# A change to a kernel

A Trainium2 kernel in raw Bass. Each change is traced through the code before it is run; then its result is given, and at the end why.

## The inputs

From the reference program:

~~~python
kernel_name = 'mk_recurrent_d1_jaxref_r8_4da4af'
~~~

The reference program's inputs, by name, type and shape:

~~~text
L0_attn_x: float32 [8, 512, 128]
L0_attn_Wkqv: float32 [4, 128, 384]
L0_attn_Wm1: float32 [4, 128, 256]
L0_attn_bm1: float32 [4, 256]
L0_attn_Wm2: float32 [4, 128, 128]
L0_attn_bm2: float32 [4, 128]
L0_attn_gn_g: float32 [4, 128]
L0_attn_gn_b: float32 [4, 128]
L0_attn_Wf1: float32 [4, 128, 256]
L0_attn_bf1: float32 [4, 256]
L0_attn_Wf2: float32 [4, 256, 128]
L0_attn_bf2: float32 [4, 128]
L0_attn_ln_g: float32 [4, 128]
L0_attn_ln_b: float32 [4, 128]
L0_ffn_gate_w: float32 [128, 8]
L0_ffn_w1: float32 [8, 128, 512]
L0_ffn_b1: float32 [8, 512]
L0_ffn_w2: float32 [8, 512, 128]
L0_ffn_b2: float32 [8, 128]
~~~

## The kernel

This version passes the check below. Parts that the changes do not touch are left out, as marked.

~~~python
import concourse.bass as bass
from concourse import mybir
from contextlib import ExitStack
def retention_moe_kernel(nc, x, Wkqv, Wm1, bm1, Wm2, bm2, gn_g, gn_b, Wf1, bf1, Wf2, bf2, ln_g, ln_b,
                         gate_w, w1, b1, w2, b2, row_floor, out):
    f32 = mybir.dt.float32
    f32r = mybir.dt.float32r
    i32 = mybir.dt.int32
    u32 = mybir.dt.uint32
    ALU = mybir.AluOpType
    ACT = mybir.ActivationFunctionType
    AX = mybir.AxisListType.X
    B, S, D = x.shape
    L = Wkqv.shape[0]
    E, FF = w1.shape[0], w1.shape[2]
    P = 128
    C = S // P
    KF = FF // P
# ... lines 19 to 32 left out
    with ctx:
        def sb(name, shape, dt=f32):
            return ctx.enter_context(nc.sbuf_tensor(name, shape, dt))
        def sem(name):
            return ctx.enter_context(nc.semaphore(name))
        pair = ctx.enter_context(nc.psum_tensor("pair", [P, 2, 512], f32))
        bank = {k: ctx.enter_context(nc.psum_tensor(f"bank{k}", [P, 512], f32)) for k in range(2, 8)}
# ... lines 40 to 44 left out
        moe_w2 = sb("moe_w2", [P, E, KF, D])
# ... lines 46 to 49 left out
        all_f1 = sb("all_f1", [P, L, 2 * D])
        f1_parts = sb("f1_parts", [P, L, 2, 2 * D], f32r)
        all_f2 = sb("all_f2", [P, L, 2, D])
# ... lines 53 to 60 left out
        before = sb("before", [P, P])
# ... lines 62 to 71 left out
        uT_h = sb("uT_h", [P, S], f32r)
        uT_l = sb("uT_l", [P, S], f32r)
        y_h = sb("y_h", [P, S], f32r)
        y_l = sb("y_l", [P, S], f32r)
        gg_sb = sb("gg_sb", [P, S])
        th_sb = sb("th_sb", [P, S])
        y_sb = sb("y_sb", [P, 2, S])
        G_sb = sb("G_sb", [P, 2, S])
        zhat = sb("zhat", [P, 2, C, D])
        rs1 = sb("rs1", [P, C])
        rs2 = sb("rs2", [P, C])
        rs3 = sb("rs3", [P, C])
        ln_st = sb("ln_st", [P, 2, C, 6])
        ln_mv = sb("ln_mv", [P, 2, C, 2])
        ln_ve = sb("ln_ve", [P, 2, C])
        ln_rs = sb("ln_rs", [P, 2, C])
        ln_nb = sb("ln_nb", [P, 2, C])
        x_st = sb("x_st", [P, NT, 6])
        x_mv = sb("x_mv", [P, NT, 2])
        x_ve = sb("x_ve", [P, NT])
        x_rs = sb("x_rs", [P, NT])
        x_nb = sb("x_nb", [P, NT])
        gs_st = sb("gs_st", [P, 2, 6])
        gs_mv = sb("gs_mv", [P, 2])
        gs = sb("gs", [P, 2])
        gn_m = sb("gn_m", [P, 2])
        gn_nv = sb("gn_nv", [P, 1])
        gn_ve = sb("gn_ve", [P, 1])
        gn_rs = sb("gn_rs", [P, 1])
        gn_sc = sb("gn_sc", [P, 1])
        gn_d = sb("gn_d", [P, 1])
        gn_bi = sb("gn_bi", [P, 1])
        table_of = sb("table_of", [P, 4])
        eps_sb = sb("eps_sb", [P, 1])
# ... lines 106 to 111 stand in the diff
        rowsT = sb("rowsT", [P, NROWS])
        scratch = moe_w2[:, :, :, :].rearrange("p e k d -> p (e k d)")
        wkqv_sb = scratch[:, 0:3 * L * D].rearrange("p (l f) -> p l f", l=L)
        w_whole = [wkqv_sb[:, l, 0:2 * D] for l in range(L - 1)] + [last_w[:, :]]
        wm1_sb = scratch[:, 3 * L * D:5 * L * D].rearrange("p (l f) -> p l f", l=L)
        wT_sb = [scratch[:, (5 * L + 3 * i) * D:(5 * L + 3 * i + 3) * D] for i in range(2)]
        fill = scratch[:, (5 * L + 6) * D:(5 * L + 6) * D + H1]
        b1_rows = sb("b1_rows", [E * KF, P])
        fill_info = sb("fill_info", [P, TILES, 2])
        TE = NT * E
        r_lg = sb("r_lg", [P, NT, E])
        r_a = sb("r_a", [P, NT, E])
        r_c = sb("r_c", [P, NT, E])
        r_oh = sb("r_oh", [P, NT, E])
        r_tot = sb("r_tot", [P, E, NT])
        r_cum = sb("r_cum", [P, E, NT])
        r_mx = sb("r_mx", [P, NT])
        r_ix = sb("r_ix", [P, NT])
        weight = sb("weight", [P, NT])
        posf = sb("posf", [P, NT])
        pos = sb("pos", [P, NT], i32)
        iota_e = sb("iota_e", [P, E])
        tile_at = sb("tile_at", [P, TILES])
        r_prev = sb("r_prev", [P, E])
        r_n = sb("r_n", [P, E])
        r_nt = sb("r_nt", [P, E])
        r_end = sb("r_end", [P, E])
        r_base = sb("r_base", [P, E])
        r_sum = sb("r_sum", [P, NT])
        r_te = sb("r_te", [P, TILES, E])
        tile_ef = sb("tile_ef", [P, TILES])
        tile_e = sb("tile_e", [P, TILES], i32)
        xt = [sb(f"xt{i}", [P, D]) for i in range(RING)]
        yt = [sb(f"yt{i}", [P, D]) for i in range(RING)]
# ... lines 146 to 176 left out
        pe_z, pe_zT = sem("pe_z"), sem("pe_zT")
# ... lines 178 to 181 left out
        gn_chain, gn_var, gn_rstd, gn_affine = sem("gn_chain"), sem("gn_var"), sem("gn_rstd"), sem("gn_affine")
        gn_done, y_done, G_done = sem("gn_done"), sem("y_done"), sem("G_done")
# ... lines 184 to 197 left out
        gn_late, p_gl, p_nb = sem("gn_late"), sem("p_gl"), sem("p_nb")
# ... lines 199 to 206 left out
        def at(l, t, late, width, count):
            b, l = (t - late) % width, l + (t - late) // width
# ... lines 209 to 211 left out
        LB = L * B
# ... lines 213 to 232 left out
        def z_bank(n, half=None):
            return bank[(6 if half == 0 else 3) if n == LAST else {LAST - 1: 2}.get(n, 7)]
# ... lines 235 to 242 left out
        def xT_bank(b):
            return pair[:, b % 2, :] if b < L else bank[2 + b % 2][:, :]
# ... lines 245 to 248 left out
        def late(n, k):
            return divmod(n + k, B)
# ... lines 251 to 258 left out
        LAST = LB - 1
# ... lines 260 to 264 left out
        HALF = S // 2
        @block.sync
        def _(sp):
# ... lines 268 to 281 left out
            sp.dma_start(all_f1[:, :, :], Wf1.rearrange("l p f -> p l f")).then_inc(f1_in, 16)
# ... lines 283 to 285 left out
            sp.dma_start(all_f2[:, :, :, :].rearrange("p l k d -> p (l k) d"),
# ... lines 287 to 300 left out
            sp.dma_start(moe_w2[:, :, :, :].rearrange("p e k d -> p (e k) d"),
# ... lines 302 to 328 left out
            def store(b, tokens, finished):
                sp.wait_ge(dve_out, finished)
                sp.dma_start(out[b, tokens].rearrange("(c p) d -> p c d", p=P),
                             y_tok[:, b, tokens].rearrange("p (c d) -> p c d", d=D)).then_inc(out_stored, 16)
            store(B - 2, slice(0, S), 2)
            store(B - 1, slice(0, HALF), 3)
            store(B - 1, slice(HALF, S), 4)
# ... lines 336 to 338 left out
        def _(pool):
# ... lines 340 to 384 left out
            def split_f1(l):
                split(all_f1[:, l, :], f1_parts[:, l, 0, :], f1_parts[:, l, 1, :])
# ... lines 387 to 436 left out
            def store(b):
                if b == 0:
                    pool.wait_ge(out_seeded, 16)
                if b == AHEAD:
                    pool.wait_ge(p_gl, 4)
                elif b < ENDING_B:
                    pool.wait_ge(e_mul, SCALED.index(b) + 1)
                else:
                    pool.wait_ge(dve_out, 1)
                pool.dma_start(out[b].rearrange("(c p) d -> p c d", p=P),
                               y_tok[:, b, :].rearrange("p (c d) -> p c d", d=D), accum_op=ALU.add)\
                    .then_inc(out_done, 16)
# ... lines 449 to 473 left out
            def gn_pow(n):
                pool.wait_ge(gn_var, n + 1)
                pool.tensor_tensor(gn_rs[:, :], gn_ve[:, :], half_neg[:, 0:1], ALU.pow).then_inc(gn_rstd, 1)
# ... lines 477 to 491 left out
            def step(l, t):
# ... lines 493 to 504 left out
                if s >= 1:
                    gn_pow(s - 1)
                if first and t == 1:
                    offsets()
                scatter(l, t, 1)
                if s >= 2:
                    ln_pow(s - 2, s % B)
                scatter(l, t, 2)
                if B - 1 <= s < B + L - 2:
                    split_f1(s - B + 2)
            def tile_rows(l, t, place):
                j = turn(l, t, place)
                if j is None or j < TILE_LAG:
                    return
                i = j - TILE_LAG
                if i == 0:
                    pool.wait_ge(info_in, 16)
                pool.wait_ge(yt_done, i + 1)
                pool.tensor_scalar(yt[ring(i)][:, :], yt[ring(i)][:, :], slot_info[:, i, 1:2], None, ALU.mult)\
                    .then_inc(yt_weighed, 1)
                pool.wait_ge(yt_weighed, i + 1)
                pool.indirect_dma_start(y_rows[:, :],
                                        bass.IndirectOffsetOnAxis(ap=slot_info[:, i, 0:1].bitcast(i32), axis=0),
                                        yt[ring(i)][:, :], None).then_inc(yt_out[ring(i)], 16)
            def ending():
                scale(0)
                gn_pow(28)
                store(0)
                ln_pow(27, 3)
                ln_shifts(27)
                scale(1)
                store(1)
                scale(2)
                rows_scale(27)
                gn_pow(29)
# ... lines 540 to 557 stand in the diff
                if s == 0:
                    split_f1(0)
                    for l in range(1, L):
                        split_w(l)
                    choose_expert()
            ending()
        @block.scalar
        def _(act):
            act.dma_start(wkqv_sb, Wkqv.rearrange("l p f -> p l f")).then_inc(kqv_in, 16)
            act.dma_start(gate_sb[:, :], gate_w).then_inc(gate_in, 16)
            def normalised_inputs():
                for b in range(B + 1):
                    if b < B:
                        act.wait_ge(x_shift, b + 1)
                        for c in range(C - 1):
                            k = b * C + c
                            last = act.activation(xn[:, k, 0:D], x_sb[:, k, :], ACT.Identity, bias=x_nb[:, k:k + 1],
                                                  scale=x_rs[:, k:k + 1])
                        last.then_inc(xn_done, 1)
                    if b:
                        act.wait_ge(pe_xT, b)
                        act.activation(hT[:, b - 1, :], xT_bank(b - 1), ACT.Copy).then_inc(xT_done, 1)
                    if 1 <= b <= L:
                        act.wait_ge(pe_wT, b)
                        need(act, pe_prod, b - 2)
                        act.activation(wT_sb[(b - 1) % 2], bank[2 + (b - 1) % 2][:, 0:3 * D], ACT.Copy)\
                            .then_inc(wT_done, 1)
                    if b == L + 1:
                        queries(0, 0)
            def tile_gelu(j):
                if j is not None and 1 <= j <= TILES:
                    i = j - 1
                    act.wait_ge(pe_h, i + 1)
                    need(act, pe_y, i)
                    for k in range(KF):
                        last = act.activation(h_T[:, k * P:(k + 1) * P], bank[5][:, k * P:(k + 1) * P], ACT.Gelu,
# ... lines 594 to 607 left out
                if w and w[0] < ENDING:
                    n, b, _ = w
                    act.wait_ge(z_half, n + 1)
                    act.wait_ge(ln_shift, n + 1)
                    for c in range(C // 2, C):
                        last = act.activation(zhat[:, b % 2, c, :], bank[7][:, c * D:(c + 1) * D], ACT.Identity,
                                              bias=ln_nb[:, b % 2, c:c + 1], scale=ln_rs[:, b % 2, c:c + 1])
                    last.then_inc(z_done, 1)
            def late_turn_before(l, t):
                if turn(l, t, EARLY) is not None or l * B + t == 0:
                    return None
                return turn(l, t - 1, LATE) if t else turn(l - 1, B - 1, LATE)
            def silu(b):
                act.wait_ge(y_in[b], 16)
                act.activation(y_tok[:, b, :], y_tok[:, b, :], ACT.Silu).then_inc(e_silu, 1)
            def table(of, k):
                act.activation(table_of[:, k:k + 1], ones[:, 0:1], of)
            def gate_silu(n):
                act.wait_ge(pe_g, n + 1)
                act.wait_ge(act_done, n)
                column = R_BM1 + 2 * (n // B) + 1
                act.activation(th_sb[:, :], bank[3][:, :], ACT.Silu, bias=rowsT[:, column:column + 1]).then_inc(th_done, 1)
            def gelu(l, t):
                if w := at(l, t, 2, B, LB):
                    n, b, li = w
                    if n == 0:
                        act.wait_ge(fb_done, 1)
                    if n == B:
                        act.wait_ge(fb_done, 2)
                    for i, k in enumerate(halves(l, t)):
                        act.wait_ge(pe_f1, n * 2 + i + 1)
                        act.activation(G_sb[:, k, :], f1_bank(n, k)[:, :], ACT.Gelu,
                                       bias=all_par[:, li, F_B + k:F_B + k + 1]).then_inc(G_done, 1)
            def last_gelu(half):
# ... lines 642 to 648 stand in the diff
                act.wait_ge(gn_chain, gn_steps(n, 1))
                act.activation(gn_d[:, :], gn_m[:, 0:1], ACT.Identity, bias=all_par[:, L - 1, W2_B:W2_B + 1], scale=-1.0)\
                    .then_inc(gn_late, 1)
            def affine(n):
                act.wait_ge(gn_rstd, n + 1)
                act.wait_ge(y_done, n)
                act.activation(gn_sc[:, :], gn_rs[:, :], ACT.Copy, scale=all_par[:, L - 1, GN_G:GN_G + 1]).then_inc(gn_late, 1)
                act.wait_ge(gn_late, 2 * (n - NO_TILES + 1))
                act.activation(gn_bi[:, :], gn_d[:, :], ACT.Identity, bias=all_par[:, L - 1, GN_B:GN_B + 1],
                               scale=gn_sc[:, :]).then_inc(gn_affine, 1)
            def shifted(n, part):
                act.wait_ge(gn_affine, n + 1)
                act.activation(y_sb[:, n % 2, part], hT[:, n % B, part], ACT.Identity, bias=gn_bi[:, :]).then_inc(gn_done, 1)
            def last_deviation(half):
                chunks = slice(half * C // 2, (half + 1) * C // 2)
                act.wait_ge(const_late, 1)
                act.wait_ge(ln_var, LAST + half + 1)
                act.activation(ln_sd[:, chunks], ln_mv[:, LAST % 2, chunks, 1], ACT.Sqrt, bias=eps_sb[:, :])\
                    .then_inc(ln_dev, 1)
            def u_high(n):
                act.wait_ge(pe_uT, n + 1)
                act.activation(uT_h[:, :], bank[2][:, :], ACT.Copy).then_inc(uT_done, 1)
            def u_whole(n):
                act.wait_ge(pe_uT, n + 1)
                act.activation(uT_sb[:, :], bank[2][:, :], ACT.Copy).then_inc(uT_done, 1)
            def queries(l, t):
                if w := at(l, t, 0, B, LB):
                    act.wait_ge(pe_q, w[0] + 1)
                    act.activation(q_sb[:, :], pair[:, 0, :], ACT.Copy).then_inc(q_done, 1)
            def group_sums(n, li):
                act.wait_ge(pe_w2, n + 1)
                need(act, pe_gn, n)
                bias = all_par[:, li, W2_B:W2_B + 1]
# ... lines 682 to 690 left out
            def step(l, t):
# ... lines 692 to 712 left out
                gelu(l, t)
# ... lines 714 to 730 left out
                if s == NO_TILES:
                    silu(2)
                    return
                if first and 1 <= t < B - 1:
                    queries(l, t + 1)
                residual(l, t)
                if turn(l + (t + 1) // B, (t + 1) % B, EARLY) is not None:
                    tile_gelu(turn(l, t, LATE))
            def ending():
                queries(*late(30, 0))
                residual(*late(28, 1))
                gate(*late(29, 1))
                table(ACT.Gelu, 0)
                gelu(*late(28, 2))
                table(ACT.Silu, 1)
                group_sums(29, L - 1)
                u_whole(30)
                queries(*late(31, 0))
                layernorm(*late(27, 3))
                silu(7)
                silu(6)
                gate_silu(30)
                centre_shift(29)
                affine(29)
                silu(4)
                shifted(29, slice(0, S))
                silu(3)
                u_whole(31)
                group_sums(30, L - 1)
                gate_silu(31)
                table(ACT.Gelu, 2)
                layernorm(*late(28, 3))
                gelu(*late(29, 2))
# ... lines 764 to 774 stand in the diff
                last_deviation(0)
                last_deviation(1)
            normalised_inputs()
            steps(step, NO_TILES + 1)
            ending()
        @block.vector
        def _(dve):
            loaded = {}
            def ln_stats(k, chunks=range(C)):
                for c in chunks:
                    last = dve.bn_stats(ln_st[:, k % 2, c, :], z_bank(k, c // 2)[:, c * D:(c + 1) * D])
                last.then_inc(ln_chain, 1)
            def ln_moments(k):
                b = k % 2
                dve.wait_ge(ln_chain, 2 * k + 1)
                for c in range(C):
                    last = dve.bn_aggr(ln_mv[:, b, c, :], ln_st[:, b, c, :])
                last.then_inc(ln_chain, 1)
                dve.wait_ge(ln_chain, 2 * k + 2)
                dve.tensor_scalar(ln_ve[:, b, :], ln_mv[:, b, :, 1], EPS, None, ALU.add)\
                    .then_inc(ln_var, 1)
            def last_stats(half):
                dve.wait_ge(pe_z, LAST + half + 1)
                ln_stats(LAST, (2 * half, 2 * half + 1))
            def last_moments(half):
                dve.wait_ge(ln_chain, 2 * LAST + half + 1)
                for c in (2 * half, 2 * half + 1):
                    last = dve.bn_aggr(ln_mv[:, LAST % 2, c, :], ln_st[:, LAST % 2, c, :])
                last.then_inc(ln_var, 1)
            def last_rstd(half):
                chunks = slice(half * C // 2, (half + 1) * C // 2)
                dve.wait_ge(ln_dev, half + 1)
                dve.reciprocal(ln_rs[:, LAST % 2, chunks], ln_sd[:, chunks]).then_inc(ln_rstd_last, 1)
            def ln_shifts(k, b):
# ... lines 809 to 875 left out
            done = [0]
            def chain(inst):
                inst.then_inc(r_step, 1)
                done[0] += 1
                dve.wait_ge(r_step, done[0])
# ... lines 881 to 918 left out
            u_pair = pair[:, :, 0:2 * H1].rearrange("p k (c w) -> p k c w", c=2)
            def tokens(v, b):
                return v[:, b * C:(b + 1) * C, 0:D]
            def weigh(what, b):
                g, y = tokens(th_y, b), y_tok[:, b, :].rearrange("p (c d) -> p c d", c=C)
                k = WEIGHED.index((what, b))
                if k == 0:
                    dve.wait_ge(scattered, 16 * NT)
                if what == "scale":
                    dve.wait_ge(e_silu, SILU.index(b) + 1)
                    dve.tensor_tensor(g, y, all_lg[:, L - 1, :].unsqueeze(1).broadcast_to([P, C, D]), ALU.mult)\
                        .then_inc(e_gl, 1)
                if what == "bias":
                    dve.wait_ge(e_gl, WEIGHED.index(("scale", b)) + 1)
                    dve.tensor_tensor(y, y, all_lb[:, L - 1, :].unsqueeze(1).broadcast_to([P, C, D]), ALU.mult)\
                        .then_inc(e_gl, 1)
                if what == "x":
                    dve.wait_ge(e_gl, WEIGHED.index(("bias", b)) + 1)
                    dve.tensor_tensor(y, y, x_sb[:, b * C:(b + 1) * C, :], ALU.add).then_inc(e_gl, 1)
            def centre(n, chunks=range(C)):
# ... lines 939 to 941 left out
                if n == LAST:
                    dve.wait_ge(ln_var, LAST + 1 + chunks[0] // 2)
# ... lines 944 to 947 left out
            def finish(n, centred, chunks=range(C)):
# ... lines 949 to 953 left out
                if n < LAST:
# ... lines 955 to 961 left out
            def state_sums(n):
                dve.wait_ge(pe_S, n + 1)
                dve.tensor_copy(S_sb[:, 0, :], pair[:, 1, 0:H1]).then_inc(S_part, 1)
                for c in range(1, C - 1):
                    dve.wait_ge(S_part, n * (C - 2) + c)
                    dve.tensor_tensor(S_sb[:, c, :], pair[:, 1, c * H1:(c + 1) * H1], S_sb[:, c - 1, :], ALU.add)\
                        .then_inc(S_part if c < C - 2 else S_done, 1)
            def mask(n):
                dve.wait_ge(pe_A, n + 1)
                dve.tensor_tensor(A_sb[:, :, :], pair[:, 0, :].rearrange("p (c i) -> p c i", c=C),
# ... lines 972 to 977 left out
            def gated(n):
                if n < LAST - 1:
# ... lines 980 to 985 left out
                dve.scalar_tensor_tensor(gg_sb[:, :], bank[2][:, :], all_par[:, n // B, VAL_B:VAL_B + 1],
                                         gg_sb[:, :] if n < LAST - 1 else th_sb[:, :],
# ... lines 988 to 1011 left out
            def group_mean(n, k):
                dve.wait_ge(gs_chain, k + 2)
                if n == LAST:
# ... lines 1015 to 1020 left out
            def last_sum_stats(half):
                dve.wait_ge(pe_w2, LAST + half + 1)
                last = dve.bn_stats(gs_st[:, half, :], pair[:, half, 0:HALF])
                if half:
                    last.then_inc(gs_chain, 1)
            def last_group_sums():
# ... lines 1027 to 1029 left out
                group_mean(LAST, k)
            def last_y(half):
                part = slice(half * HALF, (half + 1) * HALF)
                dve.wait_ge(gn_done, LAST + half + 1)
                dve.scalar_tensor_tensor(y_sb[:, LAST % 2, part], pair[:, half, 0:HALF], gn_sc[:, :],
                                         y_sb[:, LAST % 2, part], ALU.mult, ALU.add).then_inc(y_done, 1)
# ... lines 1036 to 1043 left out
            def gn_moments(l, t):
                if w := at(l, t, 1, B, LB):
                    n, b, _ = w
                    dve.wait_ge(pe_gn, n + 1)
                    dve.tensor_copy(gn_m[:, 0:2], means_bank(n)[:, 0:2]).then_inc(gn_chain, 1)
                    dve.wait_ge(gn_chain, gn_steps(n, 1))
                    dve.scalar_tensor_tensor(gn_nv[:, :], gn_m[:, 0:1], gn_m[:, 0:1],
                                             gn_m[:, 1:2] if n < NO_TILES else means_bank(n)[:, 1:2],
                                             ALU.mult, ALU.subtract).then_inc(gn_chain, 1)
                    dve.wait_ge(gn_chain, gn_steps(n, 2))
                    dve.tensor_scalar(gn_ve[:, :], gn_nv[:, :], -1.0, EPS, ALU.mult, ALU.add).then_inc(gn_var, 1)
            def step(l, t):
# ... lines 1056 to 1094 left out
                for stage in ((gn_moments, z_stats, split_u) if first and 1 <= t < B - 1 else
                              (split_u, gn_moments, z_stats)):
# ... lines 1097 to 1101 left out
                    count_tiles()
                    gelu_bias()
                y_residual(l, t)
                if first and t == 1:
                    add_rank()
                if first and t == B - 2:
                    later_biases()
                tile_expert(l + (t + 1) // B, (t + 1) % B, EARLY)
                if not (first and 2 <= t < B - 1):
                    z_hat(l, t)
            def ending():
                gn_moments(*late(28, 1))
                split_u(*late(29, 0))
                gn_shift(*late(28, 1))
                state_sums(30)
                y_residual(*late(28, 1))
                mask(30)
                z_stats(*late(27, 2))
                z_moments(*late(27, 2))
                gate_tanh(29)
                gated(29)
                normalise_u(30)
                late_z_hat(27)
                weigh("scale", 5)
                gn_moments(*late(29, 1))
                state_sums(31)
                mask(31)
                weigh("scale", 6)
                weigh("scale", 7)
                gated(30)
                normalise_u(31)
                late_y(29)
                z_stats(*late(28, 2))
                z_moments(*late(28, 2))
# ... lines 1136 to 1159 stand in the diff
                finish(30, 2)
                last_stats(1)
                last_moments(1)
                last_rstd(0)
                centre(31, (0, 1))
                finish(31, 3, (0, 1))
                last_rstd(1)
                centre(31, (2, 3))
                finish(31, 4, (2, 3))
            def z_stats(l, t):
                if w := at(l, t, 2, B, LB):
                    dve.wait_ge(pe_z, w[0] + 1)
                    ln_stats(w[0])
            def z_moments(l, t):
                if w := at(l, t, 2, B, LB):
                    ln_moments(w[0])
            def gn_shift(l, t):
                if w := at(l, t, 1, B, LB):
                    n, b, li = w
                    dve.wait_ge(gn_rstd, n + 1)
                    dve.tensor_tensor(gn_sc[:, :], gn_rs[:, :], all_par[:, li, GN_G:GN_G + 1], ALU.mult)\
                        .then_inc(gn_chain, 1)
                    dve.tensor_tensor(gn_d[:, :], all_par[:, li, W2_B:W2_B + 1], gn_m[:, 0:1], ALU.subtract)\
                        .then_inc(gn_chain, 1)
                    dve.wait_ge(gn_chain, gn_steps(n + 1, 0))
                    dve.scalar_tensor_tensor(gn_bi[:, :], gn_d[:, :], gn_sc[:, :], all_par[:, li, GN_B:GN_B + 1],
                                             ALU.mult, ALU.add).then_inc(gn_affine, 1)
            def y_residual(l, t):
                if w := at(l, t, 1, B, LB):
                    n, b, _ = w
                    dve.wait_ge(gn_done, n + 1)
                    dve.tensor_tensor(y_sb[:, n % 2, :], y_sb[:, n % 2, :], hT[:, b, :], ALU.add).then_inc(y_done, 1)
            def z_hat(l, t):
# ... lines 1193 to 1233 left out
        def _(pe):
            mm = nc.tensor.matmul
            pe.wait_ge(const_made, 7)
            def weights_T(l):
                need(pe, wT_done, l - 1)
                for j, part in enumerate((1, 0, 2)):
                    last = pe.transpose(bank[2 + l % 2][:, j * D:(j + 1) * D],
                                        wkqv_sb[:, l, part * D:(part + 1) * D], ident[:, :])
                last.then_inc(pe_wT, 1)
            def products(l):
                pe.wait_ge(wT_done, l + 1)
                need(pe, prod_done, l - 1)
                dst, src = bank[4 + l % 2], wT_sb[l % 2]
                mm(dst[:, 0:D], src[:, 0:D], src[:, D:2 * D], start=True, stop=True)
                mm(dst[:, D:3 * D], src[:, 2 * D:3 * D], wm1_sb[:, l, :], start=True, stop=True).then_inc(pe_prod, 1)
            def logits(b):
                pe.wait_ge(xT_done, b + 1)
                for c in range(C):
                    k = b * C + c
                    last = mm(bank[7][:, k * E:(k + 1) * E], hT[:, b, c * P:(c + 1) * P], gate_sb[:, :],
                              start=True, stop=True)
                last.then_inc(pe_gate, 1)
            def keep_warm(count, dst=bank[6]):
                for _ in range(count):
                    mm(dst[:, 0:2 * P], ident[:, :], ones[:, :], start=True, stop=True)
            def transposed_inputs():
                keep_warm(8)
                for b in range(B):
# ... lines 1262 to 1274 left out
                    if b == 0:
                        keep_warm(1)
# ... lines 1277 to 1309 left out
            def tile_back(l, t, place):
# ... lines 1311 to 1316 left out
                for k in range(KF):
                    last = mm(bank[5][:, 0:D], h_T[:, k * P:(k + 1) * P],
                              moe_w2[:, bass.ds(e, 1), k, :].rearrange("p a d -> p (a d)"),
                              start=k == 0, stop=k == KF - 1)
                last.then_inc(pe_y, 1)
            def tile_front(l, t, place, gelu_read):
# ... lines 1323 to 1325 left out
                if 1 <= j <= TILES:
# ... lines 1327 to 1330 left out
                    for k in range(KF):
                        last = mm(bank[5][:, k * P:(k + 1) * P], w1_t[ring(i)][:, k * P:(k + 1) * P], xtT[:, :],
                                  start=True, stop=True)
                    last.then_inc(pe_h, 1)
                if j < TILES:
                    pe.wait_ge(xt_in[ring(j)], 16 * (rounds(j) + 1))
                    need(pe, xtT_done, j)
                    pe.wait_ge(G_done, gelu_read)
                    pe.transpose(bank[4][:, 0:P], xt[ring(j)][:, :], ident[:, :]).then_inc(pe_xt, 1)
            def bias_product(dst, layer):
                for k in range(2):
                    last = mm(dst[:, 2 * layer + k:2 * layer + k + 1], all_f1[:, layer, k * D:(k + 1) * D],
# ... lines 1343 to 1346 left out
                    pe.wait_ge(r_ranked, 1)
                if 3 <= t < 3 + L - 1:
                    bias_product(bank[5], t - 2)
                if t == 3 + L - 1:
                    pe.wait_ge(bias1_in, 16)
                    pe.transpose(bank[5][:, 2 * L:2 * L + E * KF], b1_rows[:, :], ident[0:E * KF, 0:E * KF])\
                        .then_inc(pe_fb, 1)
            def parts_product(dst, weights, cols, high, low, done):
                mm(dst[:, :], weights[:, 0, cols], high[:, :], start=True, stop=False)
                mm(dst[:, :], weights[:, 1, cols], high[:, :], start=False, stop=False)
                mm(dst[:, :], weights[:, 0, cols], low[:, :], start=False, stop=True).then_inc(done, 1)
            def gelu_first(l, t, i):
                if w := at(l, t, 2, B, LB):
                    n, b, li = w
                    k = halves(l, t)[i]
                    if parted(l, t):
                        if b in (0, 7):
                            pe.wait_ge(part_made, parts_made("f1", li))
                        pe.wait_ge(y_split, parted_steps(l, t))
                    else:
                        pe.wait_ge(y_done, n + 1)
                    need(pe, G_done, 2 * n)
                    if k == 0 and n < NO_TILES - 1:
                        need(pe, gg_done, n + 2)
                    elif k == 0:
                        pe.wait_ge(yt_done, TILES)
                        need(pe, gn_chain, gn_steps(NO_TILES, 2) if n >= NO_TILES else 0)
                    else:
                        if l:
                            need(pe, xtT_done, turned(turns_before(l, t, LATE)))
                    cols = slice(k * D, (k + 1) * D)
                    if parted(l, t):
                        parts_product(f1_bank(n, k), f1_parts[:, li], cols, y_h, y_l, pe_f1)
                    else:
# ... lines 1381 to 1389 stand in the diff
                w = at(l, t, 3, B, LB)
                if w and w[0] < LAST_LAYER:
                    n, b, _ = w
                    pe.wait_ge(z_done, n + 1)
                    for c in range(C):
                        last = pe.transpose(bank[7][:, c * P:(c + 1) * P], zhat[:, b % 2, c, :], ident[:, :])
                    last.then_inc(pe_zT, 1)
            def u_by_feature(l, t):
                if w := at(l, t, 0, B, LB):
                    n, b, _ = w
                    pe.wait_ge(u_done, n + 1)
                    need(pe, act_done, n)
                    for c in range(C):
                        last = pe.transpose(bank[2][:, c * P:(c + 1) * P], u_sb[:, c, :], ident[:, :])
                    last.then_inc(pe_uT, 1)
            def gelu_second(l, t):
                if w := at(l, t, 2, B, LB):
                    n = w[0]
                    need(pe, hT_done, min(n, LAST_LAYER))
                    if n == LAST - 1:
                        pe.wait_ge(act_done, LAST + 1)
                    elif n > LAST_LAYER:
                        pe.wait_ge(z_done, n)
                    if n == 0:
                        pe.wait_ge(fb_done, 1)
                        pe.wait_ge(f2_in, 16)
                    pe.wait_ge(G_done, 2 * n + 2)
                    z_chunks(n, range(C))
            def last_gelu_second(half):
                pe.wait_ge(G_done, 2 * LAST + half + 1)
                if half == 0:
                    pe.wait_ge(y_done, LAST)
                else:
# ... lines 1423 to 1434 stand in the diff
                    n, b, _ = w
                    pe.wait_ge(gs_done, n + 1)
                    if n < NO_TILES:
                        need(pe, G_done, 2 * n)
                        pe.wait_ge(gg_done, n + 1)
                    mean = mean_all if n >= NO_TILES - 1 else mean_of
                    mm(means_bank(n)[:, 0:2], mean[:, :], gs[:, :], start=True, stop=True).then_inc(pe_gn, 1)
            def late_means(n):
                pe.wait_ge(gs_done, n + 1)
                if n == NO_TILES:
                    pe.wait_ge(G_done, 2 * n)
                else:
                    pe.wait_ge(th_done, LAST + 1)
                    pe.wait_ge(gn_chain, gn_steps(n - 1, 2))
                mean = mean_of if n == LAST else mean_all
                mm(means_bank(n)[:, 0:2], mean[:, :], gs[:, :], start=True, stop=True).then_inc(pe_gn, 1)
            def token_rows(n, c):
                k = n % B * C + c
                return xn[:, k, 0:H1] if n < B else htok[:, k, :]
            def item_ready(n):
                if n >= B:
                    pe.wait_ge(htok_done, n - B + 1)
                    pe.wait_ge(hT_done, n - B + 1)
                need(pe, u_done, n)
            def states(n):
                for c in range(C - 1):
                    last = mm(pair[:, 1, c * H1:(c + 1) * H1], token_rows(n, c)[:, 0:D], token_rows(n, c), start=True, stop=True)
                last.then_inc(pe_S, 1)
            def query(n):
                mm(pair[:, 0, :], next_m[:, n // B, :], hT[:, n % B, :], start=True, stop=True).then_inc(pe_q, 1)
            def parts_gate(n):
                w = all_w[:, n // B]
                pe.wait_ge(uT_done, n + 1)
# ... lines 1468 to 1470 left out
                mm(bank[3][:, :], w[:, 0, D:2 * D], uT_h[:, :], start=True, stop=False)
                mm(bank[3][:, :], w[:, 1, D:2 * D], uT_h[:, :], start=False, stop=False)
                pe.wait_ge(uT_split, n + 1)
                mm(bank[3][:, :], w[:, 0, D:2 * D], uT_l[:, :], start=False, stop=True).then_inc(pe_g, 1)
            def parts_value(n):
                parts_product(bank[2], all_w[:, n // B], slice(0, D), uT_h, uT_l, pe_a)
            def late_gate(n):
                pe.wait_ge(uT_done, n + 1)
                if n == LAST:
# ... lines 1480 to 1483 left out
                mm(bank[3][:, :], last_w[:, D:2 * D], uT_sb[:, :], start=True, stop=True).then_inc(pe_g, 1)
            def late_value(n):
                pe.wait_ge(uT_done, n + 1)
                mm(bank[2][:, :], last_w[:, 0:D], uT_sb[:, :], start=True, stop=True).then_inc(pe_a, 1)
            def scores(n):
                pe.wait_ge(q_done, n + 1)
                for c in range(C):
                    at_c = slice(c * P, (c + 1) * P)
                    last = mm(pair[:, 0, at_c], hT[:, n % B, at_c], q_sb[:, at_c], start=True, stop=True)
                last.then_inc(pe_A, 1)
            def outputs(n):
                pe.wait_ge(A_done, n + 1)
                pe.wait_ge(S_done, n + 1)
                for c in range(C):
                    dst = pair[:, c // 2, (c % 2) * H1:(c % 2 + 1) * H1]
                    last = mm(dst, A_sb[:, c, :], token_rows(n, c), start=True, stop=c == 0)
                    if c:
                        last = mm(dst, q_sb[:, c * P:(c + 1) * P], S_sb[:, c - 1, :], start=False, stop=True)
                last.then_inc(pe_u, 1)
            def second_weight(n):
# ... lines 1504 to 1506 left out
                if n < LAST - 1:
# ... lines 1508 to 1510 left out
                mm(bank[6][:, :], all_w2[:, n // B, :], gg_sb[:, :], start=True, stop=True).then_inc(pe_w2, 1)
            def last_second_weight(half):
                pe.wait_ge(act_done, LAST + 1)
                pe.wait_ge(u_done, LB)
                mm(pair[:, half, 0:HALF], all_w2[:, L - 1, :], gg_sb[:, half * HALF:(half + 1) * HALF],
                   start=True, stop=True).then_inc(pe_w2, 1)
            def step(l, t):
# ... lines 1518 to 1535 left out
                if first and t == 1:
                    pe.wait_ge(chosen, 1)
                    oh = r_oh[:, :, :].rearrange("p t e -> p (t e)")
                    mm(bank[5][:, 0:TE], before[:, :], oh, start=True, stop=True)
                    mm(bank[5][:, TE:2 * TE], ones[:, 0:P], oh, start=True, stop=True).then_inc(pe_prefix, 1)
# ... lines 1541 to 1561 left out
                for stage in ((gelu_second, u_by_feature) if first and t == 1 else
                              (gelu_second, means, u_by_feature) if first and 2 <= t < B - 1 else
                              (gelu_second, u_by_feature, means) if s >= NO_TILES else
                              (u_by_feature, gelu_second, means)):
                    stage(l, t)
                tile_front(l, t, LATE, n2 * 2 + 2)
                if l == 0 and t == B - 2:
                    pe.wait_ge(route_done, 1)
            def ending():
                item_ready(30)
                query(30)
                states(30)
                parts_gate(29)
                scores(30)
                parts_value(29)
                gelu_first(*late(28, 2), 0)
                gelu_first(*late(28, 2), 1)
                outputs(30)
                second_weight(29)
                item_ready(31)
                u_by_feature(*late(30, 0))
                query(31)
                states(31)
                late_means(29)
                late_value(30)
                scores(31)
                late_gate(30)
                outputs(31)
                gelu_second(*late(28, 2))
                u_by_feature(*late(31, 0))
                second_weight(30)
                late_gate(31)
                late_value(31)
                gelu_first(*late(29, 2), 0)
                gelu_first(*late(29, 2), 1)
                late_means(30)
# ... lines 1598 to 1611 stand in the diff
            steps(step, NO_TILES + 1)
            ending()
_INS = ['L0_attn_x', 'L0_attn_Wkqv', 'L0_attn_Wm1', 'L0_attn_bm1', 'L0_attn_Wm2', 'L0_attn_bm2', 'L0_attn_gn_g',
        'L0_attn_gn_b', 'L0_attn_Wf1', 'L0_attn_bf1', 'L0_attn_Wf2', 'L0_attn_bf2', 'L0_attn_ln_g', 'L0_attn_ln_b',
        'L0_ffn_gate_w', 'L0_ffn_w1', 'L0_ffn_b1', 'L0_ffn_w2', 'L0_ffn_b2']
def kernel(**inputs):
    import numpy as np
    import concourse.bacc as bacc
    from concourse import mybir as mb
    from concourse.bass_utils import run_bass_kernel_spmd
    nc = bacc.Bacc("TRN2", target_bir_lowering=False, num_devices=1)
    arrays, args = {}, []
    for name in _INS:
        a = np.ascontiguousarray(inputs[name])
        arrays[f"in_{name}"] = a
        args.append(nc.dram_tensor(f"in_{name}", a.shape, mb.dt.from_np(a.dtype), kind="ExternalInput").ap())
    B, S, D = inputs['L0_attn_x'].shape
    i = np.arange(S, dtype=np.float32).reshape(S // 128, 128).T
    arrays["row_floor"] = np.ascontiguousarray(np.sqrt(np.float32(D)) * (1 + np.sqrt(i))).astype(np.float32)
    args.append(nc.dram_tensor("row_floor", arrays["row_floor"].shape, mb.dt.float32, kind="ExternalInput").ap())
    out = nc.dram_tensor("out", (B, S, D), mb.dt.float32, kind="ExternalOutput").ap()
    retention_moe_kernel(nc, *args, out)
    r = run_bass_kernel_spmd(nc, [arrays], core_ids=[0])
    return r.results[0]["out"]
~~~

## The check

Each version is built for the chip and then run in the instruction-level simulator with its race detector on. The run must end, and the outputs must be finite and agree with the reference within bounds. A version can fail by a data race, a semaphore race, a deadlock, NaN or inf, wrong values, a read of memory that it has not written, or a refusal by the build. The simulator fills memory that was never written with NaN and refuses most reads of bytes that still belong to an earlier tile.

## Change 1, to the kernel above

~~~diff
--- before.py
+++ after.py
@@ -106,6 +106,7 @@
         last_w = sb("last_w", [P, 2 * D])
         uT_sb = sb("uT_sb", [P, S])
         ln_sd = sb("ln_sd", [P, C])
+        G_last = moe_w2[:, 0:2, :, :].rearrange("p e k d -> p e (k d)")
         NROWS = 10 * L
         R_BM1, R_BM2, R_GG, R_GB, R_BF1, R_BF2, R_LG, R_LB = (L * k for k in (0, 2, 3, 4, 5, 7, 8, 9))
         rows = sb("rows", [NROWS, P])
@@ -540,18 +541,19 @@
                 rows_shift(27)
                 weigh_scale()
                 weigh_bias()
+                store(2)
                 ln_pow(28, 4)
                 ln_shifts(28)
                 scale(3)
-                store(2)
+                store(3)
                 gn_pow(30)
-                store(3)
+                pool.wait_ge(gn_late, 4)
+                gn_pow(31)
                 scale_ahead()
                 shift_ahead()
-                gn_pow(31)
                 ln_pow(29, 5)
+                store(5)
                 store(4)
-                store(5)
                 ln_pow(30, 6)
             for s in range(NO_TILES + 1):
                 step(s // B, s % B)
@@ -642,7 +644,7 @@
                 part = slice(half * HALF, (half + 1) * HALF)
                 act.wait_ge(pe_f1, 2 * LAST + half + 1)
                 for k in range(2):
-                    done = act.activation(G_sb[:, k, part], bank[5 - half][:, k * HALF:(k + 1) * HALF], ACT.Gelu,
+                    done = act.activation(G_last[:, k, part], pair[:, half, k * HALF:(k + 1) * HALF], ACT.Gelu,
                                           bias=all_par[:, L - 1, F_B + k:F_B + k + 1])
                 done.then_inc(G_done, 1)
             def centre_shift(n):
@@ -764,11 +766,11 @@
                 centre_shift(30)
                 affine(30)
                 shifted(30, slice(0, S))
-                gelu(*late(30, 2))
                 centre_shift(31)
                 affine(31)
                 shifted(31, slice(0, HALF))
                 shifted(31, slice(HALF, S))
+                gelu(*late(30, 2))
                 last_gelu(0)
                 last_gelu(1)
                 table(ACT.Sqrt, 3)
@@ -1136,24 +1138,25 @@
                 weigh("bias", 7)
                 weigh("bias", 6)
                 weigh("bias", 5)
+                weigh("x", 6)
                 gated(31)
                 late_z_hat(28)
                 gn_moments(*late(30, 1))
                 last_sum_stats(0)
                 last_sum_stats(1)
                 last_group_sums()
+                dve.wait_ge(gn_late, 4)
+                gn_moments(*late(31, 1))
                 late_y(30)
                 z_stats(*late(29, 2))
-                gn_moments(*late(31, 1))
+                last_y(0)
+                last_y(1)
                 z_moments(*late(29, 2))
                 centre(29)
-                weigh("x", 6)
                 finish(29, 1)
-                last_y(0)
-                last_y(1)
+                weigh("x", 7)
                 z_stats(*late(30, 2))
                 z_moments(*late(30, 2))
-                weigh("x", 7)
                 centre(30)
                 last_stats(0)
                 last_moments(0)
@@ -1381,9 +1384,8 @@
                         mm(f1_bank(n, k)[:, :], all_f1[:, li, cols], y_sb[:, n % 2, :], start=True, stop=True).then_inc(pe_f1, 1)
             def last_gelu_first(half):
                 pe.wait_ge(y_done, LAST + half + 1)
-                pe.wait_ge(G_done, 2 * LAST)
                 for k in range(2):
-                    last = mm(bank[5 - half][:, k * HALF:(k + 1) * HALF], all_f1[:, L - 1, k * D:(k + 1) * D],
+                    last = mm(pair[:, half, k * HALF:(k + 1) * HALF], all_f1[:, L - 1, k * D:(k + 1) * D],
                               y_sb[:, LAST % 2, half * HALF:(half + 1) * HALF], start=True, stop=True)
                 last.then_inc(pe_f1, 1)
             def zhat_by_feature(l, t):
@@ -1423,12 +1425,13 @@
                     pe.wait_ge(gn_chain, gn_steps(LAST, 2))
                 z_chunks(LAST, (2 * half, 2 * half + 1))
             def z_chunks(n, chunks):
+                g = G_last if n == LAST else G_sb
                 for c in chunks:
                     at_c = slice(c * P, (c + 1) * P)
                     dst = z_bank(n, c // 2)[:, at_c]
                     mm(dst, y_sb[:, n % 2, at_c], ident[:, :], start=True, stop=False, is_transpose=True)
                     for k in range(2):
-                        last = mm(dst, G_sb[:, k, at_c], all_f2[:, n // B, k, :], start=False, stop=k == 1)
+                        last = mm(dst, g[:, k, at_c], all_f2[:, n // B, k, :], start=False, stop=k == 1)
                 last.then_inc(pe_z, 1)
             def means(l, t):
                 if w := at(l, t, 1, B, LB):
@@ -1598,14 +1601,13 @@
                 last_second_weight(0)
                 last_second_weight(1)
                 keep_warm(1, bank[2])
+                late_means(31)
                 gelu_second(*late(29, 2))
-                late_means(31)
                 gelu_first(*late(30, 2), 0)
                 gelu_first(*late(30, 2), 1)
-                keep_warm(2, bank[2])
-                gelu_second(*late(30, 2))
                 last_gelu_first(0)
                 last_gelu_first(1)
+                gelu_second(*late(30, 2))
                 last_gelu_second(0)
                 last_gelu_second(1)
             transposed_inputs()
~~~

### Trace

1. Hunks in order.
 - `G_last`: a view of `moe_w2[:, 0:2]`.
 - Pool ending: `store(2)` and `store(3)` move earlier, `store(5)` goes before `store(4)`, and `gn_pow(31)` moves up behind `gn_late >= 4`.
 - `last_gelu`: reads `pair[:, half]` and writes `G_last`.
 - Scalar ending: `gelu` of item 30 moves behind both `shifted(31, ...)`.
 - Vector ending: `gn_moments` of 31 goes before `late_y(30)` behind `gn_late >= 4`; `last_y` goes before `centre(29)`; `weigh("x", 6)` and `weigh("x", 7)` move.
 - `last_gelu_first`: writes `pair`, and the `G_done` wait is dropped.
 - `z_chunks`: takes `G_last` for item 31.
 - PE ending: `late_means(31)` goes before `gelu_second` of 29, one keep_warm is removed, and `last_gelu_first` goes before `gelu_second` of 30.

2. Does `G_last` overwrite live weights? The MoE weights are last read by `tile_back`. `gelu_first` waits `yt_done, TILES` for the half k == 0 of late items, and the last gelu comes after those. Each `k` row of `G_last` holds KF*D columns; `part` goes up to S = 512 (C = 4 chunks, one bank). `h_T` and bank 5 carry KF*P columns, and KF = 4 gives 512. KF's value is not printed as a number. The writes at G_done 2*31+half+1 come before `last_gelu_second(half)` reads. Closed as far as printed.

3. Is `pair[:, half]` free when `last_gelu_first(half)` writes it? `last_y(half)` reads `pair[:, half, 0:HALF]` and increments `y_done` to 32 and 33. The PE waits for `LAST + half + 1` = 32, 33. The halves are separate banks, so the Vector read of bank 1 does not meet the write of bank 0. The dropped `G_done` wait guarded banks 4 and 5, no longer used here. Closed by `pe.wait_ge(y_done, LAST + half + 1)`.

4. Does `gn_late >= 4` cover the shared statistics? Item 29 gives counts 1 and 2, `centre_shift(30)` gives 3 and the `gn_sc` write of `affine(30)` gives 4, consistent with the wait `2 * (n - NO_TILES + 1)` for NO_TILES = 29. At 4 both the `gn_m` read and the `gn_rs` read of item 30 are finished. `gn_moments` of 31 may rewrite `gn_m`, and `gn_pow(31)` may rewrite `gn_rs`. `gn_sc` is rewritten by `affine(31)` only after `y_done >= 31`, which is `late_y(30)`. `gn_d` is protected because `shifted(30)` waits `gn_affine >= 31`. Closed.

5. Can the new order deadlock? `affine(30)` needs `gn_rstd` 31 and `y_done` 30, both from work issued before the new waits. PE's `last_gelu_first(0)` needs `y_done` 32; Vector first needs `pe_z` 30, issued earlier on PE. `gelu_second` of 30 needs `G_done` 62, from `gelu` behind `shifted(31)`, which needs `pe_gn` 32, also issued earlier. Pool's `store(5)` needs `dve_out` 1 after `ln_pow(29, 5)`. The relative order of weigh calls is unchanged. No cycle.

6. What does `shifted(31, part)` overwrite? It writes `y_sb[:, n % 2, part]`, so `y_sb[:, 1]`. Item 29 uses the same slot: `z_chunks(29)` reads `y_sb[:, n % 2, at_c]` as the transposed operand. Which wait puts that read before the write?
 - Before: Scalar ran `gelu` of 30 first, waiting `pe_f1` 61 and 62. PE issued `gelu_first` of 30 behind `gelu_second` of 29, and matmuls complete in program order per the Trainium skill's TensorE page. That ordered the read.
 - After: `gelu` of 30 is behind `shifted(31)`. The remaining waits include `gn_affine` 32, and in `affine(31)` `gn_rstd` 32 and `y_done` 31.

7. Is the order recovered through those? `gn_rstd` 32 needs `gn_var` 32 from `gn_moments` of 31, which waits `pe_gn` 32. That comes from `late_means(31)`, now issued before `gelu_second` of 29. `y_done` 31 is `late_y(30)`, on Vector before `z_stats` of 29, the first printed wait for `pe_z` 30. Pool's path adds `gn_late` 4, earlier stores and other earlier work, and no wait for `pe_z` 30. The earlier `gelu` of 29 proves only that item 29's first products were read; `gelu_second` of 29 itself waits on that gelu's `G_done` 60. The body of `late_y` is left out, but nothing printed shows a `pe_z` wait there.

8. Are the two close in time? After `late_means(31)` PE runs twelve matmuls and transposes, while the other engines run a short chain of small statistics, `late_y(30)` and the shift. The write can fall inside the read window. `last_y` is safe, since `z_stats` of 29 is ahead of it.

9. Remaining: `G_sb` for item 30 is still written after `z_chunks(29)`, through `pe_f1` 61. z banks: 29 uses 7, 30 uses 2, 31 uses 6 and 3; bank 6's reader `late_y(30)` finishes before `y_done` 31. No fault found.

10. The forecast is an unordered write after read on `y_sb[:, 1]`: Scalar's `shifted(31, ...)` against PE's transposes of item 29. It exists on every schedule as a missing edge; wrong values would need the timing to coincide. The only reservation is the unseen `late_y`.

Verdict before the run: it fails with a data race (chance of passing: 17 in 100).

### Result

The version failed with a data race.

~~~text
RaceCondition: Single-core race (core 0)
WRITE(y_sb) without proper synchronization with prior op READ(y_sb) which is PE instruction #1899, but this WRITE is only synchronized with PE instructions through #1898.
Prior Instruction I-9888 :  PE Matmult wait:S[G_done]>=60 out=[dt.float32@bank7_set:[[512, 128], [1, 128]]] in=[dt.float32@ident_set:[[128, 128], [1, 128]], dt.float32@y_sb_set+512:[[1024, 128], [1, 128]]] start_tensor_calc=True stop_tensor_calc=False is_transpose=True tile_size=(128, 128) tile_position=(0, 0) 
Current Instruction I-2528 : ACT Activation wait:S[gn_affine]>=32 out=[dt.float32@y_sb_set+512:[[1024, 128], [1, 256]]] in=[dt.float32@hT_set+3584:[[4096, 128], [1, 256]], dt.float32@gn_bi_set:[[1, 128], [1, 1]], 1, 0] func=ActivationFunctionType.Identity  update:S[gn_done]++1
~~~

## Trying a fix

Steps 6 and 7 found this fault. The reader, PE #1899 with `G_done` >= 60, is item 29's first transpose in `z_chunks`; the writer, I-2528 with `gn_affine` >= 32, is `shifted(31, slice(0, HALF))` on `y_sb` offset 512. The missing edge is `pe_z` >= 30.

~~~diff
--- before.py
+++ after.py
@@ -769,4 +769,5 @@
                 centre_shift(31)
                 affine(31)
+                act.wait_ge(pe_z, LAST - 1)
                 shifted(31, slice(0, HALF))
                 shifted(31, slice(HALF, S))
~~~

`pe_z` reaches 30 on the last matmul of `z_chunks(29)`, after every read of that `y_sb` slot, so both shifts and `last_y` are ordered. No cycle appears: `gelu_second` of 29 needs `G_done` 60 and `z_done` 29, produced earlier, and increment 31 of `pe_z` follows the counted ones on PE. The remaining risk is a hidden second fault in the moved stores, `weigh` calls or left-out `late_y` and `means_bank`. Chance of passing: 86 in 100.

The patched version passed the check.

The run confirms that `act.wait_ge(pe_z, LAST - 1)` supplies the missing order and that no checked fault remains; the patched version was not run on a chip. The patch cures the fault and keeps every moved line. It orders somewhat more than the reads need: the first-half shift also waits for chunks 2 and 3 of item 29 and for the `G_sb` products. The forecast's "`z_done` 29, produced earlier" rests partly on left-out lines.

## Why change 1 failed

Engines are ordered only by semaphores, as the Trainium skill's overview states, so a write to a slot that another engine reads needs a wait, direct or through a chain of waits, that a signal after the last read satisfies.

Before the change, three paths gave that order: `gelu(*late(30, 2))` ran ahead of the shifts, `late_means(31)` followed item 29's stage on PE, and `gn_moments` of 31 followed `z_stats` of 29, which waits for `pe_z` 30, on Vector. The change moved all three.

The same fault could give wrong values on hardware, because the shift can replace data that the transposes still have to read (not run).

The trace in hindsight. The forecast was right, by the real cause. Steps 6 and 7 decided it and hold.

Step 2 guessed KF = 4, and steps 7 and 9 rested on the left-out body of `late_y`. Step 5's claim about `store(5)` rested on the unprinted values of `AHEAD` and `ENDING_B`.

The result settles the doubt about `late_y`: it supplies no ordering past #1898. The patched version, with only the added wait, shows no checked fault in the `G_last`, `pair` or statistics reuse of steps 2 to 4, and its run ended, as step 5 expected of the new order.

To carry over. When work is reordered around a write to a reused buffer slot, look for the wait, direct or through a chain, that proves the reads of the slot's earlier item are complete. Check each moved instruction that used to carry that order indirectly, here `gelu` of 30, `late_means(31)` and `gn_moments` of 31.
